# A change to a kernel

A Trainium2 kernel in raw Bass. Each change is traced through the code before it is run; then its result is given, and at the end why.

## The inputs

The reference program's inputs, by name, type and shape:

~~~text
L0_attn_x: float32 [1, 8192, 512]
L0_attn_W_in: float32 [512, 1536]
L0_attn_b_in: float32 [1536]
L0_attn_short_w: float32 [1536, 3]
L0_attn_short_b: float32 [1536]
L0_attn_W1: float32 [3, 64]
L0_attn_b1: float32 [64]
L0_attn_f1: float32 [64]
L0_attn_W2: float32 [64, 64]
L0_attn_b2: float32 [64]
L0_attn_f2: float32 [64]
L0_attn_W3: float32 [64, 512]
L0_attn_b3: float32 [512]
L0_attn_filter_bias: float32 [512]
L0_attn_W_out: float32 [512, 512]
L0_attn_b_out: float32 [512]
L0_ffn_controller: float32 [512, 32, 4]
L0_ffn_f1: float32 [512, 32, 4, 32]
L0_ffn_bias: float32 [32, 4, 32]
L0_ffn_f2: float32 [32, 4, 32, 512]
~~~

## The kernel

This version passes the check below. Parts that the changes do not touch are left out, as marked.

~~~python
from contextlib import ExitStack
import concourse.bass as bass
import numpy as np
from concourse import mybir
ALU = mybir.AluOpType
ACT = mybir.ActivationFunctionType
AX = mybir.AxisListType
F32 = mybir.dt.float32
F32R = mybir.dt.float32r
ds = bass.ds
P = 128
L = 8192
D = 512
DT = D // P
HID = 64
CH = 512
NCH = L // CH
NB = CH // P
N = 2 * L
N2 = 64
N1 = L // N2
SLOTS = 128
SPITCH = 2 * N2 + 2
ZPITCH = 2 * SLOTS + 2
ES = 128
EF = 32
GT = 32
G = L // GT
NT = L // P
Q = ES // 4
EPS = 1e-5
AHEAD = 3
ONE = 1
class Semaphores:
    def __init__(self, ctx, nc):
        self.ctx, self.nc, self.new = ctx, nc, []
    def __call__(self, name):
        self.new.append(self.ctx.enter_context(self.nc.semaphore(name)))
        return self.new[-1]
    def start(self, nc):
        new, self.new = self.new, []
        with nc.Block(no_gpsimd_drain=True) as block:
            def inc(part):
                def _(eng):
                    for made in new[part::5]:
                        eng.sem_clear(made)
                        eng.sem_inc(made, ONE)
                return _
            for part, on in enumerate((block.sync, block.scalar, block.vector, block.tensor, block.gpsimd)):
                on(inc(part))
class Steps:
    def __init__(self, eng, sem, base=0):
        self.eng, self.sem, self.base, self.n = eng, sem, base, 0
    def __call__(self, ins):
        ins.then_inc(self.sem, 1)
        self.n += 1
        self.eng.wait_ge(self.sem, ONE + self.base + self.n)
def split_high(copy, high, x):
    return copy(high, x)
def split_low(eng, low, x, high):
    return eng.tensor_tensor(low, x, high.bitcast(F32), ALU.subtract)
def product(pe, out, a, b, start, stop):
    pe.matmul(out, a[0], b[0], start=start, stop=False)
    pe.matmul(out, a[1], b[0], start=False, stop=False)
    return pe.matmul(out, a[0], b[1], start=False, stop=stop)
def pipelined(eng, count, body):
    def step(j, off):
        def at(lag):
            s, use = (off + lag) % 2, j + (off + lag) // 2
            return (s, use) if not isinstance(j, int) or 0 <= 2 * use + s < count else None
# ... lines 71 to 78 left out
def front_tables(ctx, nc):
    def sb(name, shape, dt=F32):
        return ctx.enter_context(nc.sbuf_tensor("f_" + name, shape, dt))
# ... lines 82 to 85 left out
def output_tables(ctx, nc):
    def sb(name, shape, dt=F32):
        return ctx.enter_context(nc.sbuf_tensor("t_" + name, shape, dt))
# ... lines 89 to 93 left out
def front_phase(nc, sem, A, S, F):
# ... lines 95 to 98 left out
    with ExitStack() as ctx:
        def sb(name, shape, dt=F32):
            return ctx.enter_context(nc.sbuf_tensor("p_" + name, shape, dt))
        def ps(name, shape):
            return ctx.enter_context(nc.psum_tensor("p_" + name, shape, F32))
# ... lines 104 to 107 left out
        damp, damp_c = sb("damp", [P, DT, CH]), sb("damp_c", [P, DT, NCH])
# ... lines 109 to 122 left out
        arg, turns, red = sb("arg", [P, HC]), sb("turns", [P, HC]), sb("red", [P, HC])
        h1, h2 = sb("h1", [P, HC]), sb("h2", [P, HC])
        ht = [sb(f"ht{s}", [P, 2, 2, HID]) for s in range(2)]
        hs = [sb(f"hs{s}", [P, 2 * J, 2, HID]) for s in range(2)]
        pu = [ps(f"pu{s}", [P, CH]) for s in range(3)]
        pv = ps("pv", [P, J, P])
        pz = [ps(f"ps{s}", [P, D]) for s in range(2)]
        pf = ps("pf", [P, 2, HC])
        p_h = ps("p_h", [P, 2 * J, HID])
        carried, fw_in, ones_high, ones_st, fw_high = (sem(f"p_{n}") for n in (
            "carried", "fw_in", "ones_high", "ones_st", "fw_high"))
        ones_low, fw_low = sem("p_ones_low"), sem("p_fw_low")
        w_in, consts, f_in, zeroed = [sem(f"p_w_in{x}") for x in range(W)], sem("p_consts"), sem("p_f_in"), sem("p_zeroed")
        w_high, w_low, bias_step, ready = (sem(f"p_{n}") for n in ("w_high", "w_low", "bias_step", "ready"))
        x_in, x_high, x_low, x_first = sem("p_x_in"), sem("p_x_high"), sem("p_x_low"), sem("p_x_first")
        saved_ok = sem("p_saved_ok")
        u_ps, t_ok, halo_ok, chain = (sem(f"p_{n}") for n in ("u_ps", "t_ok", "halo_ok", "chain"))
        v_ok, v_turned, vt_ok, s_ps, sout_ok = (sem(f"p_{n}") for n in ("v_ok", "v_turned", "vt_ok", "s_ps", "sout_ok"))
        arg_ps, arg2_ps, red_ok, red2_ok, h1_ok, h2_ok, f_chain, f_turned, ht_ok, h_ps, hs_ok = (
            sem(f"p_{n}") for n in ("arg_ps", "arg2_ps", "red_ok", "red2_ok", "h1_ok", "h2_ok", "f_chain", "f_turned",
                                    "ht_ok", "h_ps", "hs_ok"))
        pos_in, dft_in, x0_st, hs_st = ([sem(f"p_{n}{s}") for s in range(2)] for n in
                                        ("pos_in", "dft_in", "x0_st", "hs_st"))
        s_st = [sem(f"p_s_st{s}") for s in range(NS)]
        PER = 13
        STAGES = 2 * J
# ... lines 149 to 154 stand in the diff
            return keep[:, :, :, 0:N1] if i == 0 else halo[i % 2]
        def at(x):
            w = x % 3 * DT + x // 3
            return slice(w * P, (w + 1) * P)
        @block.sync
        def _(sp):
            xs = A["xT"].rearrange("(k p) t -> p k t", p=P)
            x0d = S["X0"].rearrange("(k p) t -> k p t", p=P)
            def load_x(g):
                if g:
                    sp.wait_ge(x_high, ONE + g)
                    sp.wait_ge(x_first, ONE + 1)
                if g >= 2:
                    sp.wait_ge(x_low, ONE + g - 1)
                c, t = wide(g), HC + (g - 1) * CH if g else 0
                sp.dma_start(xT[:, :, c], xs[:, :, t:t + c.stop]).then_inc(x_in, 16)
            def load_pos(i):
                if i >= 2:
                    sp.wait_ge(arg_ps, ONE + i - 1)
                sp.dma_start(pos[i % 2][:], A["pos"][:, i, :]).then_inc(pos_in[i % 2], 16)
            def load_dft(i):
                if i >= 2:
                    sp.wait_ge(h_ps, ONE + i - 1)
                sp.dma_start(dft[i % 2][:], A["dft1"][:, i * J:(i + 1) * J]).then_inc(dft_in[i % 2], 16)
            wd = A["W_in"].rearrange("(k p) w -> p k w", p=P)
# ... lines 180 to 202 left out
            sp.dma_start(F["fwd_x"][:], A["fwd_x"]).then_inc(carried, 16)
            sp.dma_start(F["inv"][:], A["inv"]).then_inc(carried, 16)
            def load_filter_out():
                sp.wait_ge(x_low, ONE + NCH - 1)
                w3 = A["W3"].rearrange("h (a c) -> h a c", a=2)
                b3 = A["b3"].rearrange("(o a c) -> o a c", o=1, a=2).to_broadcast([3, 2, HC])
                for r in range(2):
                    sp.dma_start(w_raw[0][r * HID:(r + 1) * HID], w3).then_inc(fw_in, 16)
                sp.dma_start(w_raw[1][0:HID], w3).then_inc(fw_in, 16)
                sp.dma_start(w_raw[1][HID:HID + 3], b3).then_inc(fw_in, 16)
            def store_x0(m):
                i, k = m // DT, m % DT
                sp.wait_ge(chain, ONE + m * PER + 4)
                sp.dma_start(x0d[k, :, i * CH:(i + 1) * CH], t[0][m % 2][:]).then_inc(x0_st[m % 2], 16)
            def store_s(n):
                i, j, r = n // STAGES, n % STAGES // 2, n % 2
                sp.wait_ge(sout_ok, ONE + n + 1)
                sp.dma_start(S["SV"][:, r * N2 + i * J + j, :], sout[n % NS][:]).then_inc(s_st[n % NS], 16)
            def store_h(i):
                sp.wait_ge(hs_ok, ONE + i + 1)
                for r in range(2):
                    sp.dma_start(S["SH"][:, r * N2 + i * J:r * N2 + (i + 1) * J, :].rearrange("p j (a h) -> p j a h", a=2),
                                 hs[i % 2][:, r * J:(r + 1) * J]).then_inc(hs_st[i % 2], 16)
            for i in range(NCH + 1):
# ... lines 227 to 236 stand in the diff
                            load_filter_out()
                    if x == 3 and 2 <= i + 1 < NCH:
                        load_pos(i + 1)
                    if x == 3 and 2 <= i < NCH:
                        load_dft(i)
                if i == NCH - 1:
                    sp.wait_ge(ones_low, ONE + 1)
                    for n, part in enumerate((0, 0, 1)):
# ... lines 245 to 250 stand in the diff
            for s in range(2):
                sp.wait_ge(x0_st[s], ONE + 16 * NCH * DT // 2)
                sp.wait_ge(hs_st[s], ONE + 32 * NCH // 2)
            for s in range(NS):
                sp.wait_ge(s_st[s], ONE + 16 * NCH * STAGES // NS)
        @block.gpsimd
        def _(pool):
            for g in range(1, NCH + 1):
                c = wide(g)
                pool.wait_ge(x_high, ONE + g + 1)
                if g >= 2:
                    pool.wait_ge(u_ps, ONE + (g - 1) * W)
                split_low(pool, xT_s[g % 2][1][:, :, c], xT[:, :, c], xT_s[g % 2][0][:, :, c]).then_inc(x_low, 1)
        @block.tensor
        def _(pe):
            def unit(g, x):
                u = g * W + x
                w = x % 3 * DT + x // 3
                c = wide(g)
                if x == 0 and g:
                    pe.wait_ge(x_low, ONE + g)
                if x == 0 and g == 0:
                    pe.wait_ge(x_first, ONE + 1)
                if g == 0:
                    pe.wait_ge(w_low, ONE + x + 1)
                if u >= 3:
                    if u - 3 < NCH * W:
# ... lines 278 to 284 left out
                    o = product(pe, pu[u % 3][:, c], [h[:, d, w * P:(w + 1) * P] for h in win_s],
                                [h[:, d, c] for h in xT_s[g % 2]], start=(d == 0), stop=(d == DT - 1))
                o.then_inc(u_ps, 1)
            def turn_v(m):
                pe.wait_ge(v_ok, ONE + m + 1)
                pe.wait_ge(vt_ok, ONE + m)
                for j in range(J):
                    o = pe.transpose(pv[:, j, :], t[2][m % 2][:, j * P:(j + 1) * P], ident[:])
                o.then_inc(v_turned, 1)
            def stage(i, x):
                n, j, r = i * STAGES + x, x // 2, x % 2
                if x == 0:
                    pe.wait_ge(vt_ok, ONE + (i + 1) * DT)
                    pe.wait_ge(dft_in[i % 2], ONE + (i // 2 + 1) * 16)
                    pe.wait_ge(ht_ok, ONE + i + 1)
                    pe.wait_ge(hs_ok, ONE + i)
                if n >= 2:
                    pe.wait_ge(sout_ok, ONE + n - 1)
                pe.matmul(pz[n % 2][:], dft[i % 2][:, j, r, :], vt[i % 2][:, j, :], start=True, stop=True
                          ).then_inc(s_ps, 1)
                o = pe.matmul(p_h[:, r * J + j, :], dft[i % 2][:, j, r, :], ht[i % 2][:, j % 2, j // 2, :],
                              start=True, stop=True)
                if x == STAGES - 1:
                    o.then_inc(h_ps, 1)
            def filter_in(i):
                pe.wait_ge(pos_in[i % 2], ONE + (i // 2 + 1) * 16)
                if i:
                    pe.wait_ge(red2_ok, ONE + i)
                pe.matmul(pf[:, 0, :], w1[:], pos[i % 2][:], start=True, stop=True).then_inc(arg_ps, 1)
            def filter_mid(i):
                pe.wait_ge(h1_ok, ONE + i + 1)
                pe.matmul(pf[:, 0, :], w2[:], h1[:], start=True, stop=True).then_inc(arg2_ps, 1)
            def filter_turn(i):
                pe.wait_ge(h2_ok, ONE + i + 1)
                pe.wait_ge(ht_ok, ONE + i)
                for b in range(2):
                    o = pe.transpose(pf[:, 1, b * P:(b + 1) * P], h2[:, b * P:(b + 1) * P], ident[:])
                o.then_inc(f_turned, 1)
            for x in range(W):
                unit(0, x)
            pe.wait_ge(consts, ONE + 16 * NK)
            pe.wait_ge(f_in, ONE + 16 * NF)
            for i in range(NCH + 1):
# ... lines 328 to 344 stand in the diff
                c = wide(g)
                act.wait_ge(x_in, ONE + (g + 1) * 16)
                if g >= 2:
                    act.wait_ge(u_ps, ONE + (g - 1) * W)
                split_high(nc.scalar.copy, xT_s[g % 2][0][:, :, c], xT[:, :, c]).then_inc(x_high, 1)
            def keep_halo(g, x):
                w = x % 3 * DT + x // 3
                if g >= 2:
                    act.wait_ge(chain, ONE + ((g - 2) * DT + x // 3) * PER + (x % 3 + 1) * 4)
                into, last = (halo[g % 2][:, w], slice(HC, CH)) if g else (keep[:, w, :, 1:N1 + 1], slice(0, HC))
                nc.scalar.copy(into, pu[(g * W + x) % 3][:, last].rearrange("p (a n) -> p a n", a=2)).then_inc(halo_ok, 1)
            def tap(i, x):
                r, k = x % 3, x // 3
                n, m = i * W + x, i * DT + k
                w = r * DT + k
                act.wait_ge(u_ps, ONE + W + n + 1)
                if m >= 2:
                    if r == 0:
                        act.wait_ge(x0_st[m % 2], ONE + m // 2 * 16)
                    elif r == 1:
                        act.wait_ge(v_ok, ONE + m - 1)
                    else:
                        act.wait_ge(v_turned, ONE + m - 1)
                if i == NCH - 1:
                    nc.scalar.activation(t[r][m % 2][:, HC:CH].rearrange("p (a n) -> p a n", a=2), keep[:, w, :, 1:N1 + 1],
# ... lines 370 to 373 left out
                if i + 1 < NCH:
                    keep_halo(i + 1, x)
            def keep_vt(m):
                i, k = m // DT, m % DT
                act.wait_ge(v_turned, ONE + m + 1)
                if i >= 2:
                    act.wait_ge(s_ps, ONE + (i - 1) * STAGES)
                nc.scalar.copy(vt[i % 2][:, :, k * P:(k + 1) * P], pv[:]).then_inc(vt_ok, 1)
            def keep_s(n):
                act.wait_ge(s_ps, ONE + n + 1)
                if n >= NS:
                    act.wait_ge(s_st[n % NS], ONE + n // NS * 16)
                nc.scalar.copy(sout[n % NS][:], pz[n % 2][:]).then_inc(sout_ok, 1)
            def sine(i, n):
                act.wait_ge((red_ok, red2_ok)[n], ONE + i + 1)
                if i:
                    act.wait_ge((arg2_ps, f_turned)[n], ONE + i)
                nc.scalar.activation((h1, h2)[n][:], red[:], ACT.Sin).then_inc((h1_ok, h2_ok)[n], 1)
            def high_w(x):
                act.wait_ge(w_in[x], ONE + 16)
                split_high(nc.scalar.copy, win_s[0][:, :, at(x)], win[x]).then_inc(w_high, 1)
            high(0)
            for x in range(4):
                high_w(x)
            for x in range(W):
                if x == 6:
                    high(1)
                if x + 4 < W:
                    high_w(x + 4)
                act.wait_ge(u_ps, ONE + x + 1)
                keep_halo(0, x)
            act.wait_ge(ready, ONE + 2)
            for i in range(NCH + 1):
                if i == NCH - 1:
                    act.wait_ge(fw_in, ONE + 80)
                    split_high(nc.scalar.copy, F["ones"][0][:], ones[:]).then_inc(ones_high, 1)
                    split_high(nc.scalar.copy, F["w_a"][:].rearrange("p (a c) -> p a c", a=2), w_raw[0]).then_inc(fw_high, 1)
                    split_high(nc.scalar.copy, F["w_b"][:].rearrange("p (a c) -> p a c", a=2), w_raw[1][0:HID + 3]).then_inc(fw_high, 1)
# ... lines 412 to 432 stand in the diff
            dve.memset(w2[:], 0.0).then_inc(zeroed, 1)
            dve.wait_ge(x_high, ONE + 1)
            split_low(dve, xT_s[0][1][:, :, wide(0)], xT[:, :, wide(0)], xT_s[0][0][:, :, wide(0)]).then_inc(x_first, 1)
            for x in range(W):
                dve.wait_ge(w_high, ONE + x + 1)
                split_low(dve, win_s[1][:, :, at(x)], win[x], win_s[0][:, :, at(x)]).then_inc(w_low, 1)
            dve.wait_ge(consts, ONE + 16 * NK)
            step = Steps(dve, bias_step)
            step(dve.tensor_tensor(tsum[:], taps[:, :, 0], taps[:, :, 1], ALU.add))
            step(dve.tensor_tensor(tsum[:], tsum[:], taps[:, :, 2], ALU.add))
            step(dve.tensor_tensor(tbias[:], bin_[:], tsum[:], ALU.mult))
            dve.tensor_tensor(tbias[:], tbias[:], sbias[:], ALU.add).then_inc(ready, 1)
            step(dve.tensor_scalar(nbin[:], bin_[:], -1.0, None, ALU.mult))
            dve.wait_ge(bias_step, ONE + 4)
            dve.tensor_copy(keep[:, :, :, 0],
                            nbin[:].rearrange("p (w a) -> p w a", a=1).to_broadcast([P, W, 2])).then_inc(ready, 1)
            dve.wait_ge(ready, ONE + 2)
            dve.wait_ge(f_in, ONE + 16 * NF)
            magic = float(1.5 * 2 ** 23)
            c1 = 6.28125
            c2 = float(np.float32(np.round((2 * np.pi - c1) * 2 ** 20) / 2 ** 20))
            c3 = float(np.float32(2 * np.pi - c1 - c2))
            pi = float(np.nextafter(np.float32(np.pi), np.float32(0)))
            def angles(i, n):
                dve.wait_ge((arg_ps, arg2_ps)[n], ONE + i + 1)
                if n:
                    dve.wait_ge(h1_ok, ONE + i + 1)
                    dve.wait_ge(red_ok, ONE + i + 1)
                elif i:
                    dve.wait_ge(h2_ok, ONE + i)
                    dve.wait_ge(red2_ok, ONE + i)
                b, f = 2 * n, 2 * n + 1
                step = Steps(dve, f_chain, (2 * i + n) * 6)
                step(dve.tensor_scalar(arg[:], pf[:, 0, :], par[:, b:b + 1], par[:, f:f + 1], ALU.add, ALU.mult))
                step(dve.tensor_scalar(turns[:], arg[:], float(1 / (2 * np.pi)), magic, ALU.mult, ALU.add))
                step(dve.tensor_scalar(turns[:], turns[:], magic, None, ALU.subtract))
                for c in (c1, c2, c3):
                    step(dve.scalar_tensor_tensor(arg[:], turns[:], -c, arg[:], ALU.mult, ALU.add))
                dve.tensor_scalar(red[:], arg[:], pi, -pi, ALU.min, ALU.max).then_inc((red_ok, red2_ok)[n], 1)
            def taps_add(i, x):
                r, k = x % 3, x // 3
                n, m = i * W + x, i * DT + k
                w = r * DT + k
                T, U, B = t[r][m % 2], pu[(W + n) % 3], halo_of(i)
                base = m * PER + 4 * r
                def add(c, src, tap):
                    to = T[:, c].rearrange("p (a n) -> p a n", n=N1)
                    return dve.scalar_tensor_tensor(to, src.rearrange("p (a n) -> p a n", n=N1) if len(src.shape) == 2 else src,
                                                    taps[:, w, tap:tap + 1], to, ALU.mult, ALU.add)
                dve.wait_ge(t_ok, ONE + n + 1)
                known = 2 * N1 if i == NCH - 1 else 3 * N1
                if i == NCH - 1:
                    add(slice(3 * N1, CH), keep[:, w, 0:1, 1:N1 + 1], 1).then_inc(saved_ok, 1)
                add(slice(0, N1), B[:, w, 1:2, :], 1).then_inc(chain, 1)
                if i + 1 < NCH:
                    dve.wait_ge(halo_ok, ONE + W + n + 1)
                add(slice(N1, N1 + known), U[:, 0:known], 1).then_inc(chain, 1)
                dve.wait_ge(chain, ONE + base + 2)
                if i == NCH - 1:
                    dve.wait_ge(saved_ok, ONE + x + 1)
                add(slice(HC, CH), U[:, 0:HC], 0).then_inc(chain, 1)
                add(slice(0, HC), B[:, w, :, :], 0).then_inc(chain, 1)
            def gate(m):
                i, k, q = m // DT, m % DT, m % 2
                dve.wait_ge(chain, ONE + m * PER + 12)
                dve.scalar_tensor_tensor(t[2][q][:], t[2][q][:], damp_c[:, k, i:i + 1], t[1][q][:], ALU.mult, ALU.mult
                                         ).then_inc(chain, 1)
                dve.wait_ge(chain, ONE + m * PER + 13)
                dve.tensor_tensor(t[2][q][:], t[2][q][:], damp[:, k, :], ALU.mult).then_inc(v_ok, 1)
            def keep_ht(i):
                dve.wait_ge(f_turned, ONE + i + 1)
                if i >= 2:
                    dve.wait_ge(h_ps, ONE + i - 1)
                dve.tensor_copy(ht[i % 2][:].rearrange("p b h j -> p (b h j)"), pf[:, 1, :]).then_inc(ht_ok, 1)
            def keep_hs(i):
                dve.wait_ge(h_ps, ONE + i + 1)
                if i >= 2:
                    dve.wait_ge(hs_st[i % 2], ONE + i // 2 * 32)
                dve.tensor_copy(hs[i % 2][:], p_h[:].rearrange("p (j a) h -> p j a h", a=1).to_broadcast(
                    [P, 2 * J, 2, HID])).then_inc(hs_ok, 1)
            for i in range(NCH + 1):
                if i == NCH - 1:
                    w_a, w_b = (F[n][:].rearrange("p (a c) -> p a c", a=2) for n in ("w_a", "w_b"))
                    dve.wait_ge(ones_high, ONE + 1)
                    split_low(dve, F["ones"][1][:], ones[:], F["ones"][0][:]).then_inc(ones_low, 1)
# ... lines 518 to 537 stand in the diff
    NA, NH, NV, NG, NY, NT2, NZ = 4, 3, 4, 3, 3, 2, 3
    B = N2
    LAG = 2
    with ExitStack() as ctx:
        def sb(name, shape, dt=F32):
            return ctx.enter_context(nc.sbuf_tensor("q_" + name, shape, dt))
        def ps(name, shape):
            return ctx.enter_context(nc.psum_tensor("q_" + name, shape, F32))
        fwd, fwd_h, fwd_x, inv, w_a, w_b = (F[n] for n in ("fwd", "fwd_h", "fwd_x", "inv", "w_a", "w_b"))
        wout = sb("wout", [P, DT, D])
        av = [sb(f"av{s}", [P, 2, D]) for s in range(NA)]
        ah = [sb(f"ah{s}", [P, 2, 2 * HID]) for s in range(NA)]
        h_a = [sb(f"h_a{s}", [P, 3, 2 * B], F32R) for s in range(NH)]
        h_b = [sb(f"h_b{s}", [HID + 3, 3, 2 * B], F32R) for s in range(NH)]
        v = [sb(f"v{s}", [P, 2, D]) for s in range(NV)]
        y = [sb(f"y{s}", [P, 2, D]) for s in range(NY)]
        y2 = [sb(f"y2{s}", [P, 2, D]) for s in range(NT2)]
        z = [sb(f"z{s}", [P, 2, D]) for s in range(NZ)]
        pv = [ps(f"pv{s}", [P, D]) for s in range(2)]
        ph = ps("ph", [P, 3, 2, B])
        pg = [ps(f"pg{r}", [P, D]) for r in range(NG)]
        pz = [ps(f"pz{s}", [P, D]) for s in range(2)]
        carried, tiles_in, w_in, w_high, w_low = (sem(f"q_{n}") for n in ("carried", "tiles_in", "w_in", "w_high", "w_low"))
        v_ps, v_ok, h_ps, h_high, h_ok, g_ps, g_used, y_ok, z_ps, z_ok = (sem(f"q_{n}") for n in (
            "v_ps", "v_ok", "h_ps", "h_high", "h_ok", "g_ps", "g_used", "y_ok", "z_ps", "z_ok"))
        loaded = [sem(f"q_loaded{s}") for s in range(NA)]
        ones_got = [sem(f"q_ones_got{s}") for s in range(NH)]
        stored = [sem(f"q_stored{s}") for s in range(NZ)]
        sem.start(nc)
        block = ctx.enter_context(nc.Block(no_gpsimd_drain=True))
        def blocks(p):
            return 3 if p == 0 else 2
        def products(p):
            last = 2 if p == 0 else 0
            return ((0, 0, y, 0), (last, 1, y, 1), (1, 1, y2, 0), (1, 0, y2, 1))
        def tile(p, r):
            return r if p == 0 else 2 * p + 1 + r
        def consumed(k):
            if k < 3:
                return (1, 4, 2)[k]
            p, r = (k - 1) // 2, (k - 1) % 2
            return 4 * p + (2, 4)[r]
        @block.sync
        def _(sp):
            def load(p):
                s = p % NA
                if p >= NA:
                    sp.wait_ge(v_ps, ONE + 2 * (p - NA) + 2)
                    sp.wait_ge(h_ps, ONE + p - NA + 1)
                sp.dma_start(av[s][:], S["SV"][2 * p:2 * p + 2, 0:2 * N2, :].rearrange("a p c -> p a c")
                             ).then_inc(loaded[s], 16)
                sp.dma_start(ah[s][:], S["SH"][2 * p:2 * p + 2, :, :].rearrange("a p c -> p a c")
                             ).then_inc(loaded[s], 16)
            def load_ones(p):
                s = p % NH
                if p >= NH:
                    sp.wait_ge(g_ps, ONE + tile(p - NH, 1) + 1)
                n = blocks(p)
# ... lines 596 to 635 left out
        @block.tensor
# ... lines 637 to 688 left out
        @block.scalar
# ... lines 690 to 720 left out
        @block.gpsimd
# ... lines 722 to 732 left out
        @block.vector
        def _(dve):
# ... lines 735 to 739 left out
            def multiply(p):
# ... lines 741 to 745 left out
                for r, half, dst, to in products(p):
                    k = tile(p, r)
                    dve.wait_ge(g_ps, ONE + k + 1)
                    into = (y[p % NY] if dst is y else y2[p % NT2])[:, to, :]
# ... lines 750 to 755 left out
def output_phase(nc, sem, A, S, O):
# ... lines 757 to 761 left out
    with ExitStack() as ctx:
        def sb(name, shape):
            return ctx.enter_context(nc.sbuf_tensor("o_" + name, shape, F32))
        def ps(name, shape):
            return ctx.enter_context(nc.psum_tensor("o_" + name, shape, F32))
# ... lines 767 to 771 left out
        gate = [sb(f"gate{s}", [P, DT, P]) for s in range(2)]
        offs = [sb(f"offs{s}", [P, DT, P]) for s in range(2)]
        y = [sb(f"y{s}", [P, DT, P]) for s in range(2)]
        y_s = [[ctx.enter_context(nc.sbuf_tensor(f"o_y_{n}{s}", [P, DT, P], F32R)) for n in ("high", "low")]
               for s in range(2)]
        stats = [sb(f"stats{s}", [P, 6]) for s in range(2)]
        mv = [sb(f"mv{s}", [P, 4]) for s in range(2)]
        std = [sb(f"std{s}", [P, 1]) for s in range(2)]
        xT = [sb(f"xT{s}", [P, DT, 2, P]) for s in range(2)]
        logit = sb("logit", [P, N1, 2, GT])
        top = [sb(f"top{s}", [P, N1]) for s in range(2)]
        took = [sb(f"took{s}", [P, 2, 8, ES // 2]) for s in range(NK)]
        pc = [ps(f"pc{s}", [P, DT, P]) for s in range(2)]
        po = [ps(f"po{s}", [P, D]) for s in range(2)]
        px = ps("px", [P, DT, P])
        pl = ps("pl", [P, 2, P])
        pt = [ps(f"pt{s}", [P, 4, ES]) for s in range(2)]
        z_in, x0_in = ([sem(f"o_{n}{s}") for s in range(NZ)] for n in ("z_in", "x0_in"))
        x_in, x1_st = ([sem(f"o_{n}{s}") for s in range(NR)] for n in ("x_in", "x1_st"))
        take_st, took_st = sem("o_take_st"), [sem(f"o_took_st{s}") for s in range(NK)]
        (c_ps, c_used, gate_ok, offs_ok, y1_ok, y_ok, x_sum, o_ps, res_ok, stats_ok, var_ok, std_ok, inv_ok, norm_ok,
         out_ok, x_turned, xT_ok, l_ps, l_ok, top_ok, take_ok, t_ps) = (sem(f"o_{n}") for n in (
             "c_ps", "c_used", "gate_ok", "offs_ok", "y1_ok", "y_ok", "x_sum", "o_ps", "res_ok", "stats_ok", "var_ok",
             "std_ok", "inv_ok", "norm_ok", "out_ok", "x_turned", "xT_ok", "l_ps", "l_ok", "top_ok", "take_ok",
             "t_ps"))
        took_ok = [sem(f"o_took_ok{s}") for s in range(2)]
        y_high, y_low = sem("o_y_high"), sem("o_y_low")
        tie = np.linspace(0.0, 1e-06, GT, dtype=np.float32)
        sem.start(nc)
        block = ctx.enter_context(nc.Block(no_gpsimd_drain=True))
        def chosen(n):
            if n == TILES + 3:
                return range(UNITS, 2 * UNITS)
            u = n - HALF - 4
            return range(u, u + 1) if 0 <= u < UNITS else range(0)
        STEPS = range(-1, TILES + 4)
        @block.sync
        def _(sp):
            x0d = S["X0"].rearrange("(k p) (n t) -> n p k t", p=P, t=P)
            xd = A["x"].rearrange("a (p n) d -> (a n) p d", n=N2)
            x1d = S["X1"].rearrange("(p n) d -> n p d", n=N2)
            def load_z(n):
                s = n % NZ
                if n >= NZ:
                    sp.wait_ge(c_ps, ONE + n - NZ + 1)
                sp.dma_start(zin[s][:], S["Z"][n, 0:2 * SLOTS, :].rearrange("(r k) c -> k r c", r=2)
                             ).then_inc(z_in[s], 16)
                if n >= AHEAD:
                    sp.dma_start(idft[s][:], A["idft2"][:, n]).then_inc(z_in[s], 16)
            def load_x0(n):
                s = n % NZ
                if n >= NZ:
                    sp.wait_ge(gate_ok, ONE + n - NZ + 1)
                    sp.wait_ge(offs_ok, ONE + n - NZ + 1)
                sp.dma_start(x0[s][:], x0d[n]).then_inc(x0_in[s], 16)
            def load_x(n):
                s = n % NR
                if n >= NR:
# ... lines 830 to 860 left out
        @block.gpsimd
        def _(pool):
            for n in range(TILES):
# ... lines 864 to 867 left out
                pool.tensor_tensor(gate[n % 2][:], x0[n % NZ][:], grow_c[:, :, n:n + 1].to_broadcast([P, DT, P]),
# ... lines 869 to 872 left out
        @block.tensor
# ... lines 874 to 931 left out
        @block.scalar
# ... lines 933 to 974 left out
        @block.vector
        def _(dve):
            def gated(n):
# ... lines 978 to 985 left out
                dve.tensor_tensor(y[s][:], y[s][:], gate[s][:], ALU.mult).then_inc(y1_ok, 1)
# ... lines 987 to 1045 left out
def experts_phase(nc, sem, A, S):
# ... lines 1047 to 1064 left out
    with ExitStack() as ctx:
        def sb(name, shape, dt=F32):
            return ctx.enter_context(nc.sbuf_tensor("e_" + name, shape, dt))
# ... lines 1068 to 1076 left out
        hid = [sb(f"hid{s}", [P, GH]) for s in range(2)]
        out = [sb(f"out{s}", [P, 4, D]) for s in range(NO)]
        take = [sb(f"take{s}", [P, P]) for s in range(NI)]
        res = [sb(f"res{s}", [P, D]) for s in range(NR)]
        stats = [sb(f"stats{s}", [P, 6]) for s in range(2)]
        mv = [sb(f"mv{s}", [P, 4]) for s in range(2)]
        std = [sb(f"std{s}", [P, 1]) for s in range(2)]
        pd = ctx.enter_context(nc.psum_tensor("e_pd", [P, ND, 2, DT, EH, 2], F32))
        pc = [ctx.enter_context(nc.psum_tensor(f"e_pc{s}", [P, D], F32)) for s in range(2)]
        banks = pd[:].rearrange("p b h k e g -> p (b h) (k e g)")
        po = [banks[:, 0:2, :], banks[:, 2:4, :]]
        ph = [banks[:, 4 + s, 0:GH] for s in range(2)]
        rows = taken[:].rearrange("p (k e g) -> p k e g", k=DT, e=EH)
        late = taken[:, 0:NL * LW].rearrange("p (s w) -> p s w", w=LW)
        consts, eps_ok = sem("e_consts"), sem("e_eps_ok")
        pair_in = [sem(f"e_pair_in{s}") for s in range(NX)]
        picked_in, pick_ok = [sem(f"e_picked_in{s}") for s in range(NK)], sem("e_pick_ok")
        tile_ps, taken_ok = sem("e_tile_ps"), [sem(f"e_taken_ok{s}") for s in range(2)]
        h_ps, hid_ok, o_ok = ([sem(f"e_{n}{s}") for s in range(2)] for n in ("h_ps", "hid_ok", "o_ok"))
        ff_in = [sem(f"e_ff_in{s}") for s in range(NF)]
        o_ps = sem("e_o_ps")
        stored = [sem(f"e_stored{s}") for s in range(NO)]
        inter_in = [sem(f"e_inter_in{s}") for s in range(NI)]
        res_in, res_st = ([sem(f"e_{n}{s}") for s in range(NR)] for n in ("res_in", "res_st"))
        late_in, late_res, late_st = ([sem(f"e_{n}{s}") for s in range(NL)] for n in ("late_in", "late_res", "late_st"))
        c_ps, res_ok, stats_ok, var_ok, std_ok, inv_ok, norm_ok, out_ok = (sem(f"e_{n}") for n in (
            "c_ps", "res_ok", "stats_ok", "var_ok", "std_ok", "inv_ok", "norm_ok", "out_ok"))
        sem.start(nc)
        block = ctx.enter_context(nc.Block(no_gpsimd_drain=True))
        def pair_tile(c, j):
            r = j % NX
            return xt[r][:] if r < 2 else out[(c + r // 2 - 1) % NO][:, r % 2 * 2:r % 2 * 2 + 2, :]
        def stores_before(x, quads):
            return ONE + 16 * len(range(x, quads, NO))
        def inter_of(m):
            if m < NT0:
                return inter[m % NI][:], take[m % NI][:]
            v = late[:, (m - NT0) % NL, :]
            return v[:, 0:4 * D].rearrange("p (g d) -> p g d", g=4), v[:, 4 * D:4 * D + P]
        def res_of(m):
            if m < NT0:
                return res[m % NR][:]
            return late[:, (m - NT0) % NL, 4 * D + P:5 * D + P]
        def combined(c):
            return (c - 2) * len(IN_DISPATCH + IN_LAYERS)
        def in_dispatch(c, j):
            return combined(c) + IN_DISPATCH.index(j) if c >= 2 and j in IN_DISPATCH else None
        def in_layers(c, i):
            return combined(c) + len(IN_DISPATCH) + IN_LAYERS.index(i) if c >= 2 and i in IN_LAYERS else None
        @block.sync
        def _(sp):
            sp.dma_start(side[:], A["side"]).then_inc(consts, 16)
            sp.dma_start(bias[:], A["ffn_bias"]).then_inc(consts, 16)
            xd = S["X1"].rearrange("(n a p) d -> n p a d", a=2, p=P)
            xr = S["X1"].rearrange("(n p) d -> n p d", p=P)
            def load_pair(c, j):
                r = j % NX
                if j >= NX:
                    sp.wait_ge(tile_ps, ONE + (c * PH + j - NX + 1) * 2)
                elif c and r < 2:
                    sp.wait_ge(tile_ps, ONE + (c * PH - NX + r + 1) * 2)
                elif c:
# ... lines 1139 to 1171 left out
                sp.dma_start(tile, S["I"][4 * m:4 * m + 4].rearrange("g e d -> e g d")).then_inc(late_in[s], 16)
# ... lines 1173 to 1180 left out
            for c in range(STEPS):
# ... lines 1182 to 1188 left out
                for j in range(PH):
                    if j + NX < PH:
                        load_pair(c, j + NX)
                    elif c + 1 < STEPS and j < NX + 2:
# ... lines 1193 to 1196 left out
                    if m is not None:
# ... lines 1198 to 1202 left out
                for i in range(QH):
# ... lines 1204 to 1211 left out
                    if m is not None:
# ... lines 1213 to 1223 left out
        @block.gpsimd
# ... lines 1225 to 1236 left out
        @block.tensor
        def _(pe):
# ... lines 1239 to 1294 left out
            for c in range(STEPS):
                for j in range(PH):
                    dispatch(c, j)
                    m = in_dispatch(c, j)
                    if m is not None:
# ... lines 1300 to 1303 left out
                for i in range(QH):
# ... lines 1305 to 1308 left out
                    if m is not None:
# ... lines 1310 to 1324 left out
        @block.scalar
        def _(act):
# ... lines 1327 to 1341 left out
            for c in range(STEPS):
                for j in range(PH):
                    keep_tile(act, nc.scalar.copy, c, 2 * j)
                    m = in_dispatch(c, j)
                    if m is not None:
                        close(m)
                for i in range(QH):
                    keep_out(act, nc.scalar.copy, 0, c * QH + i)
                    m = in_layers(c, i)
                    if m is not None:
# ... lines 1352 to 1355 left out
        @block.vector
        def _(dve):
# ... lines 1358 to 1389 left out
            for c in range(STEPS):
                for j in range(PH):
                    keep_tile(dve, dve.tensor_copy, c, 2 * j + 1)
                    m = in_dispatch(c, j)
                    if m is not None:
                        normed(m)
                hidden(c, 0)
                for i in range(QH):
# ... lines 1398 to 1401 left out
                    if m is not None:
# ... lines 1403 to 1406 left out
def program(nc, A, S):
    def run(phase, *tables):
        with ExitStack() as ctx:
            phase(nc, Semaphores(ctx, nc), A, S, *tables)
# ... lines 1411 to 1417 left out
def constants():
# ... lines 1419 to 1424 left out
    c["pos"] = pos.reshape(3, NCH, 2, CH // 2).transpose(2, 0, 1, 3).reshape(6, NCH, CH // 2)
# ... lines 1426 to 1429 left out
    c["damp_c"] = np.exp(-dk * np.arange(NCH) * J / (L - 1))
# ... lines 1431 to 1438 left out
    back = np.stack([2 * np.cos(th), -2 * np.sin(th)], axis=0) / 256
    back[0, :, :, 0] = 1 / 256
    back[1, :, :, 0] = alt[:, None] / 256
    c["idft2"] = back.transpose(3, 2, 0, 1)
# ... lines 1443 to 1445 left out
    fwd = np.block([[C, -Sn], [Sn, C]])
    inv = np.block([[C, Sn], [-Sn, C]]) / N2
# ... lines 1448 to 1462 left out
    first = fwd0.copy()
    first[:, N2] = 0
# ... lines 1465 to 1467 left out
    c["fwd_h"] = np.stack([first, fwd], axis=1)
# ... lines 1469 to 1472 left out
    ones = np.concatenate([np.concatenate([summed[:1] @ first, summed[1:] @ fwd]), np.zeros((SLOTS, N2))], axis=1)
# ... lines 1474 to 1494 left out
    A, S = {}, {}
# ... lines 1496 to 1500 left out
        S[name] = nc.dram_tensor("s_" + name, shape, F32, kind=kind).ap()
# ... lines 1502 to 1512 left out
~~~

## The check

Each version is built for the chip and then run in the instruction-level simulator with its race detector on. The run must end, and the outputs must be finite and agree with the reference within bounds. A version can fail by a data race, a semaphore race, a deadlock, NaN or inf, wrong values, a read of memory that it has not written, or a refusal by the build. The simulator fills memory that was never written with NaN and refuses most reads of bytes that still belong to an earlier tile. The race detector takes semaphore waits and drains, with what follows from them, as order. Queue order serves between TensorE's matmuls and transposes, except in the row-tile case below; on another engine it does not order a compute instruction's write after an earlier compute instruction's read, whatever the distance. It also counts as data races, when nothing orders them, two engines on one PSUM bank and 32-partition quadrant, reads included; two matmuls from different row tiles of one tiling mode into one bank and quadrant; and two Pool instructions in which different Q7 cores both read or both write the same 16 partitions, the cores being counted from each operand's start partition. A wait on an engine's compute instruction covers its earlier compute instructions. Most reads of SBUF or PSUM bytes last written under another tensor's name are refused, padding included.

## Change 1, to the kernel above

~~~diff
--- before.py
+++ after.py
@@ -149,6 +149,11 @@
         NW, NK, NF = 1, 6, 12
         sem.start(nc)
         block = ctx.enter_context(nc.Block(no_gpsimd_drain=True))
+        def copied(i, x):
+            ahead, back = {6: 0, 7: 1, 9: 2, 10: 3}, {0: 4, 1: 5, 3: 6, 4: 7}
+            if x in ahead and i >= 1:
+                return (i - 1) * STAGES + ahead[x]
+            return (i - 2) * STAGES + back[x] if x in back and i >= 2 else None
         def wide(g):
             return slice(0, CH if 0 < g < NCH else HC)
         def halo_of(i):
@@ -227,10 +232,10 @@
                 for x in range(W):
                     if i < NCH and x % 3 == 1:
                         store_x0(i * DT + x // 3)
-                    if i and x == 1 and i >= 2:
+                    if x == 4 and i >= 2:
                         store_h(i - 2)
-                    if i and x >= 4:
-                        store_s((i - 1) * STAGES + x - 4)
+                    if copied(i, x) is not None:
+                        store_s(copied(i, x))
                     if x == 0 and i + 2 <= NCH:
                         load_x(i + 2)
                         if i + 2 == NCH:
@@ -245,6 +250,8 @@
                         for a in range(2):
                             sp.dma_start(S["ONES"][n, :, :, a, :], F["ones"][part][a * HID:(a + 1) * HID].bitcast(F32)
                                          .rearrange("p (r b) -> p r b", r=3)).then_inc(ones_st, 16)
+            for n in range(NCH * STAGES - 4, NCH * STAGES):
+                store_s(n)
             store_h(NCH - 1)
             sp.wait_ge(carried, ONE + 64)
             sp.wait_ge(ones_st, ONE + 96)
@@ -328,17 +335,23 @@
                 for x in range(W):
                     if i < NCH:
                         unit(i + 1, x)
-                        if x == 0:
-                            filter_in(i)
-                        if x == 3:
-                            filter_mid(i)
-                        if x == 7:
-                            filter_turn(i)
-                    m = i * DT + x // 3 - 1
-                    if x % 3 == 2 and 0 <= m < NCH * DT:
-                        turn_v(m)
-                    if i and x >= 4:
-                        stage(i - 1, x - 4)
+                    if x % 3 != 2:
+                        continue
+                    k = x // 3
+                    first = (i - 2) * STAGES + 6 if k == 0 else (i - 1) * STAGES + 2 * k - 2
+                    if first >= 0:
+                        stage(first // STAGES, first % STAGES)
+                        stage(first // STAGES, first % STAGES + 1)
+                    if 0 <= i * DT + k - 1 < NCH * DT:
+                        turn_v(i * DT + k - 1)
+                    if k == 0 and i:
+                        filter_turn(i - 1)
+                    if k == 0 and i < NCH:
+                        filter_in(i)
+                    if k == 2 and i < NCH:
+                        filter_mid(i)
+            for x in (6, 7):
+                stage(NCH - 1, x)
         @block.scalar
         def _(act):
             def high(g):
@@ -412,21 +425,19 @@
                 for x in range(W):
                     if i < NCH:
                         tap(i, x)
-                        if x == 2:
+                        if x == 5:
                             sine(i, 0)
-                        if x == 5:
+                        if x == 11:
                             sine(i, 1)
-                        if x == 6 and i + 2 <= NCH:
+                        if x == 8 and i + 2 <= NCH:
                             high(i + 2)
                     m = i * DT + x // 3 - 2
                     if x % 3 == 0 and 0 <= m < NCH * DT:
                         keep_vt(m)
-                    if i and x >= 5:
-                        keep_s((i - 1) * STAGES + x - 5)
-                    elif i >= 2 and x == 0:
-                        keep_s((i - 1) * STAGES - 1)
-                if i == NCH:
-                    keep_s(NCH * STAGES - 1)
+                    if copied(i, x) is not None:
+                        keep_s(copied(i, x))
+            for n in range(NCH * STAGES - 4, NCH * STAGES):
+                keep_s(n)
         @block.vector
         def _(dve):
             dve.memset(w1[:], 0.0).then_inc(zeroed, 1)
@@ -518,20 +529,19 @@
                     dve.wait_ge(fw_high, ONE + 2)
                     split_low(dve, w_a[HID:P], w_raw[0][HID:P], w_a[HID:P]).then_inc(fw_low, 1)
                     split_low(dve, w_b[HID:HID + 1], w_raw[1][HID:HID + 1], w_b[HID:HID + 1]).then_inc(fw_low, 1)
-                if i >= 2:
-                    keep_hs(i - 2)
-                if i == NCH:
-                    break
                 for x in range(W):
-                    taps_add(i, x)
-                    if x % 3 == 2:
-                        gate(i * DT + x // 3)
-                    if x == 0:
-                        angles(i, 0)
-                    if x == 4:
-                        angles(i, 1)
-                    if x == 8:
-                        keep_ht(i)
+                    if i < NCH:
+                        taps_add(i, x)
+                        if x % 3 == 2:
+                            gate(i * DT + x // 3)
+                        if x == 3:
+                            angles(i, 0)
+                        if x == 10:
+                            angles(i, 1)
+                    if x == 2 and i >= 2:
+                        keep_hs(i - 2)
+                    if x == 2 and i >= 1:
+                        keep_ht(i - 1)
             keep_hs(NCH - 1)
 def frequency_phase(nc, sem, A, S, F, O):
     PAIRS = SLOTS // 2
~~~

### Trace

**Step 1. Diff, hunk by hunk.**
- Hunk 1 adds `copied(i, x)`, which maps (i, x) to a stage number n.
- Hunk 2 (sync): `store_h(i-2)` moves from x=1 to x=4; `store_s` follows `copied` (`sout`, `s_st`).
- Hunk 3 (sync): a tail loop stores the last four stages.
- Hunk 4 (tensor): stages come in pairs at x%3==2 (`pz`, `p_h`); `turn_v` follows them (`pv`). `filter_turn(i-1)` moves from x=7 of the previous trip to x=2 (`pf[:,1]`). `filter_in(i)` moves from x=0 to x=2 and `filter_mid(i)` from x=3 to x=8 (`pf[:,0]`). There is a tail pair of stages.
- Hunk 5 (scalar): `sine` moves to x=5 and x=11, `high` to x=8; `keep_s` follows `copied`.
- Hunk 6 (vector): `angles` moves to x=3 and x=10; `keep_hs(i-2)` and `keep_ht(i-1)` go to x=2. The loop no longer breaks at i=16.

**Step 2. Sizes.** NCH=16, DT=4, CH=512. `x % 3 * DT + x // 3` implies W=12. `pv` as [P, J, P] and the tap layout fit J=4, so STAGES=8. HC is 256, half a chunk. `pf` is [P, 2, 256] fp32, 2048 bytes per partition: exactly one bank holding both halves.

**Step 3. Do stage numbers agree on all three engines?**
- PE: at i=0 the values of `first` are -10, -8, -6, -4, all skipped. At i=1, k=0 gives -2, skipped, then 0, 2, 4. At i=2, k=0 gives 6, then 8, 10, 12. At i=16, k=0 gives 118, then 120, 122, 124; the tail runs 126 and 127.
- `copied`: i=1 gives 0..3 at x=6, 7, 9, 10. i=2 gives 4..7 at x=0, 1, 3, 4, then 8..11. i=16 gives 116..119, then 120..123; the tail gives 124..127.
- Every n from 0 to 127 occurs once and in order, so the counts of `s_ps`, `sout_ok` and `s_st` stay consistent.

**Step 4. Can the stages deadlock against the copies?** `stage` waits `sout_ok` ≥ ONE+n-1, so n-2 must be copied.
- At i=2, x=2, stages 6 and 7 need copies 4 and 5, done by scalar at x=0 and x=1. Those taps need units already issued by PE.
- At x=5, stages 8 and 9 need copies 6 and 7, at scalar x=3 and x=4. At x=8, stages 10 and 11 need copies 8 and 9, at x=6 and x=7.
- `stage(1,0)` also needs `vt_ok` ≥ ONE+8. m=7 is turned at PE (2,2) and kept at scalar (2,3). It needs `ht_ok` ≥ ONE+2 and `hs_ok` ≥ ONE+1, both given at vector (2,2) from `filter_turn(1)` and stage 7, issued at PE (2,2).
- No wait points forward.

**Step 5. Filter chain waits.** Trip i:
- `filter_in(i)` at PE x=2 feeds `angles(i,0)` at vector x=3, then `sine(i,0)` at scalar x=5, then `filter_mid(i)` at PE x=8.
- That feeds `angles(i,1)` at x=10, then `sine(i,1)` at x=11, then `filter_turn(i)` at PE (i+1, 2), then `keep_ht(i)` at vector (i+1, 2).
- `sine(i,1)` waits `f_turned` ≥ ONE+i, met by `filter_turn(i-1)` at PE (i, 2).
- The last trip, i=16, runs `filter_turn(15)` and `keep_ht(15)`, and `stage(15,0)` follows at x=5. The chain makes progress.

**Step 6. Who shares the bank of `pf`?** The PE order at k=0 is now `filter_turn(i-1)`, then immediately `filter_in(i)`. Take i=1.
- `filter_turn(0)` writes `pf[:, 1, ...]` and raises `f_turned` to ONE+1.
- `filter_in(1)` waits `pos_in[1]` and `pe.wait_ge(red2_ok, ONE + i)`, then writes `pf[:, 0, :]`.
- Vector `keep_ht(0)` waits `f_turned` ≥ ONE+1 and reads `pf[:, 1, :]`.

Does `red2_ok` ≥ ONE+1 imply `keep_ht(0)` is over? It is raised by `angles(0,1)` at vector (0,10), while `keep_ht(0)` sits at vector (1,2), later in that queue. It does not. `pos_in` comes from a load gated on `arg_ps` at most, and says nothing of `keep_ht`.

**Step 7. Is the opposite order enforced, `filter_in(1)` before `keep_ht(0)`?** Vector's waits up to there in trip 1 are `t_ok` and `halo_ok` for x≤2, resting on `u_ps` of unit(2,2), plus its own `chain`. That unit precedes `filter_in(1)` on PE. `keep_ht(0)` waits `f_turned`, attached to the transpose before `filter_in(1)`. At i≥2 `keep_hs` adds `h_ps`, from a stage also before it. `arg_ps` ≥ ONE+2 is waited on only in `angles(1,0)` at x=3. No order exists either way.

**Step 8. Did the earlier placement have an order?** There `filter_turn(i)` was at x=7, `keep_ht(i)` at vector x=8, and `filter_in(i+1)` followed unit(i+2, 0). A `pu` slot is reused every three units, so that unit must follow vector's taps of (i, 9), after `keep_ht(i)`. The exact wait lines (278 to 284) are left out, but the new code has no unit between the two PE operations, so no wait in there can separate them now. The first wait on `ht_ok` is in `stage(0,0)` at PE (1,5), after `filter_in(1)`.

**Step 9. Does it matter that the columns differ?** The Trainium skill's PSUM page says a TensorE write and a VectorE read of one bank and 32-partition quadrant at the same time collide even at disjoint columns. `keep_ht` reads all 128 partitions and the `filter_in` matmul writes quadrants of the same bank, starting at partition 0, so they share a quadrant whatever w1's width is. This is a data race under the stated check.

**Step 10. Remaining places.**
- `p_h`: `stage(i-1,0)` waits `hs_ok`, closing the read by `keep_hs`.
- `pz`: `sout_ok` closes it.
- `pv`: `turn_v` waits `vt_ok` ≥ ONE+m.
- `vt`: `keep_vt` for chunk c waits `s_ps` ≥ ONE+(c-1)*8, met by PE (c,2).
- `filter_mid` waits `h1_ok`, which follows `red_ok`, so `pf[:,0]` has been read. Its own bank neighbour `keep_ht(i-1)` is over by then, through `ht_ok` in `stage(i-1,0)` at x=5.
- `dft`: `load_dft(i)` waits `h_ps` ≥ ONE+i-1, met at PE (i,2).

**Step 11. Weighing.** No deadlock, counting fault or value fault was found. The unordered pair is `filter_in(i)` on TensorE and `keep_ht(i-1)` on VectorE in `pf`'s single bank, from i=1 to i=15. The two become ready nearly together. A data race reported as a PSUM bank conflict is the forecast.

Verdict before the run: it fails with a data race (chance of passing: 5 in 100).

### Result

The version failed with a data race.

~~~text
PsumBankConflict: PSUM bank conflict (core 0): DVE READ(p_pf) and the earlier PE WRITE(p_pf) both use PSUM bank 6, partitions 0-31, and nothing orders them: the earlier instruction is PE instruction #345 and engine DVE is only synchronized with PE instructions through #344.
Prior Instruction I-1284 :  PE Matmult wait:S[p_red2_ok]>=2 out=[dt.float32@p_pf_set:[[512, 128], [1, 256]]] in=[dt.float32@p_pos1_set:[[256, 6], [1, 256]], dt.float32@p_w1_set:[[128, 6], [1, 128]]] start_tensor_calc=True stop_tensor_calc=True tile_size=(32, 128) tile_position=(0, 0)  update:S[p_arg_ps]++1
Current Instruction I-6607 : DVE TensorCopy wait:S[p_f_turned]>=2 out=[dt.float32@p_ht0_set:[[256, 128], [1, 256]]] in=[dt.float32@p_pf_set+256:[[512, 128], [1, 256]]]  update:S[p_ht_ok]++1
~~~

## Trying a fix

Steps 6 and 7 found it. PE #345 is `filter_in(1)`, writing the first 256 columns of `p_pf` after `p_red2_ok`>=2; the DVE read at +256 is `keep_ht(0)`, whose `p_f_turned`>=2 reaches only #344. A repair must make `filter_in(i)` wait for `keep_ht(i-1)`, that is `ht_ok` at `ONE + i`.

~~~diff
--- before.py
+++ after.py
@@ -318,4 +318,5 @@
                 if i:
                     pe.wait_ge(red2_ok, ONE + i)
+                    pe.wait_ge(ht_ok, ONE + i)
                 pe.matmul(pf[:, 0, :], w1[:], pos[i % 2][:], start=True, stop=True).then_inc(arg_ps, 1)
             def filter_mid(i):
~~~

`ht_ok` at `ONE + i` is raised by `keep_ht(i-1)`, so the write follows the read for every i from 1 to 15. The new risk is a deadlock: `keep_ht(i-1)` at vector (i, 2) needs `f_turned`, taps up to x=2 and `h_ps` of the stages in the same PE slot, all issued before `filter_in(i)`. No count or space changes. What remains is a hidden fault, perhaps resting on left-out lines. Chance of passing: 88 in 100.

The patched version passed the check.

The patched version passes, so the bank conflict no longer shows and the deadlock that the forecast weighed did not occur; it was not run on a chip. The added wait cures the fault with real order. The "must" of the try was too strong: the opposite order, with `keep_ht(i-1)` waiting on `arg_ps` at `ONE + i + 1` for i from 1 to 15, would also separate the two (not run). It gives up the overlap of `filter_in(i)` with `keep_ht(i-1)`: PE now stops there until that read is over. The placements of the change stay, and the printed code shows no second place to mend.

## Why change 1 failed

The deciding rule, in the check and on the Trainium skill's PSUM page, is bank and quadrant, not address. In the passing kernel the units (i, 8) to (i, 11) and (i+1, 0) lay between `filter_turn(i-1)` and `filter_in(i)`; reuse of the `pu` slots likely gave the order (those wait lines are left out).

On trn2 the page measured the collision even at disjoint columns, and colliding reads mostly returned wrong data, so a chip is exposed whenever the two overlap (not run).

The trace in hindsight. The forecast was right. Step 6 decided it, step 7 ruled out the reverse order and step 9 gave the bank rule.

Step 8 is false in "The first wait on `ht_ok` is in `stage(0,0)`": `filter_turn(0)` waits it at PE (1,2), at `ONE + 0`, already met; `stage(0,0)` is the first to need an increment.

Step 6, which takes i=1, is too narrow in "gated on `arg_ps` at most" for the later loads: from trip 1 on, `load_pos` also queues behind `store_x0` waits on `chain`, though these reach only vector (i,0), before `keep_ht(i)` at (i+1,2).

Step 7's "waited on only in `angles(1,0)`" holds on vector alone: on sync, `load_pos(3)` waits `arg_ps` at `ONE + 2` too, which does not order the pair.

Step 8 also leaned on left-out lines 278 to 284, and step 2 inferred HC and J; the message confirms HC=256. The pass of the patched version agrees with steps 4, 5 and 10, which found no deadlock and no other unordered reuse.

To carry over. When a PSUM access is moved on its queue, list the other engines' accesses to the same bank and quadrant, other columns included, and check that waits still order each of them before or after it, above all where the order came from waits that the move leaves behind.
